# A change to a kernel

A Trainium2 kernel in raw Bass. Each change is traced through the code before it is run; then its result is given, and at the end why.

## The inputs

From the reference program:

~~~python
kernel_name = 'mk_cond_seq_d1_seqx_r4_7206e9'
~~~

The reference program's inputs, by name, type and shape:

~~~text
x: float32 [16, 256, 256]
cond_1024: float32 [16, 256]
L0_cond_W_ada: float32 [256, 256]
L0_cond_b_ada: float32 [256]
L0_cond_ln1_g: float32 [256]
L0_cond_ln1_b: float32 [256]
L0_cond_Wqkv: float32 [3072, 256]
L0_cond_qn_g: float32 [64]
L0_cond_qn_b: float32 [64]
L0_cond_kn_g: float32 [64]
L0_cond_kn_b: float32 [64]
L0_cond_Wout: float32 [256, 1024]
L0_cond_mlp_g: float32 [256]
L0_cond_mlp_b: float32 [256]
L0_cond_Wgate: float32 [8, 256]
L0_cond_fc1s: float32 [8, 1024, 256]
L0_cond_b1s: float32 [8, 1024]
L0_cond_fc2s: float32 [8, 256, 1024]
L0_cond_b2s: float32 [8, 256]
~~~

## The kernel

This version passes the check below. Parts that the changes do not touch are left out, as marked.

~~~python
import numpy as np
import concourse.bass as bass
from concourse import mybir
from contextlib import ExitStack
F32 = mybir.dt.float32
F32R = mybir.dt.float32r
BF16 = mybir.dt.bfloat16
I32 = mybir.dt.int32
U32 = mybir.dt.uint32
ALU = mybir.AluOpType
ACT = mybir.ActivationFunctionType
AX = mybir.AxisListType
P = 128
B, N, D = 16, 256, 256
H, HD = 16, 64
# ... lines 16 to 18 left out
EPS = 1e-5
TT = N // P
DC = D // P
HC = DD // P
UNITS = H // 2
GU = UNITS // 2
# ... lines 25 to 33 left out
FIRST_LOOPED, LAST_LOOPED = 2, B - 3
# ... lines 35 to 39 left out
def batch_slots(b):
    cur, nxt, prv = 0 <= b < B, b + 1 < B, 1 <= b <= B
# ... lines 42 to 46 left out
    if nxt:
        out += [(1, 2, "xT", "act")]
    return sorted(out)
def make_counts():
# ... lines 51 to 55 left out
    for b in range(-1, B + 1):
        cur, nxt, prv = 0 <= b < B, b + 1 < B, 1 <= b <= B
        for hp, pos, name, who in batch_slots(b):
            key = (hp, pos)
            hit("slot", b, key)
# ... lines 61 to 65 left out
            if name in ("q", "k"):
                hit("chunk", b, key)
        for hp, live in ((0, cur or b < 0), (4, nxt or prv)):
            if live:
                hit("newton", b, hp)
        for kind, live in (("x_loaded", nxt), ("xr_loaded", cur), ("tok_stored", prv)):
# ... lines 72 to 79 left out
COUNTS = make_counts()
def through(kind, b, key):
    if isinstance(b, int):
        return COUNTS[kind, b, key]
    first, second = COUNTS[kind, FIRST_LOOPED, key], COUNTS[kind, FIRST_LOOPED + 1, key]
    step = second - first
    assert COUNTS[kind, LAST_LOOPED, key] == first + step * (LAST_LOOPED - FIRST_LOOPED)
    return b * step + (first - step * FIRST_LOOPED)
# ... lines 88 to 94 left out
    who1, c1 = COUNTS["free", bi + 1, key]
    who0, c0 = COUNTS["free", bi - 1, key]
    assert who0 == who1 == who and c1 - count == count - c0
    return who, b * (c1 - count) + (count - (c1 - count) * bi)
def slot_bank(b, key):
# ... lines 100 to 105 stand in the diff
    return min(b + 2, B) if isinstance(b, int) else b + 2
def rows_before(b, hp):
    if hp == 0:
        return 0
    return b - 1
# ... lines 111 to 117 left out
def over_batches(eng, batch):
    batch(-1, cur=False, nxt=True, prv=False)
    batch(0, cur=True, nxt=True, prv=False)
    batch(1, cur=True, nxt=True, prv=True)
    with eng.Fori(FIRST_LOOPED, LAST_LOOPED + 1) as b:
        batch(b, cur=True, nxt=True, prv=True)
    batch(B - 2, cur=True, nxt=True, prv=True)
    batch(B - 1, cur=True, nxt=False, prv=True)
    batch(B, cur=False, nxt=False, prv=True)
def build(nc, x, condT, w_adaT, vecs, w_qk, w_vT, w_outT, w_gateT, experts, b2s, consts, out):
    ctx = ExitStack()
    with ctx:
# ... lines 130 to 134 left out
        def sem(name):
            return ctx.enter_context(nc.semaphore(name))
# ... lines 137 to 153 left out
        NH = 4 * GU * 2
        tok = sb("tok", [P, TT, D])
        xh2 = sb("xh2", [P, TT, D])
        var = sb("var", [P, NH + 4])
        log_var = sb("log_var", [P, NH + 4])
        guess = sb("guess", [P, NH + 4])
# ... lines 160 to 164 left out
        mv = sb("mv", [P, 4, 2])
# ... lines 166 to 179 left out
        xr_sb = sb("xr_sb", [P, TT, D])
# ... lines 181 to 188 left out
        ssum = sb("ssum", [P, NH])
        V = [sb(f"V{i}", [P, TT, GW]) for i in range(2)]
        qkT = [sb(f"qkT{i}", [P, 2 * N]) for i in range(2)]
        qk_hi = [sb(f"qk_hi{i}", [P, 2 * N], F32R) for i in range(2)]
        qk_lo = [sb(f"qk_lo{i}", [P, 2 * N], F32R) for i in range(2)]
        m = [sb(f"m{i}", [P, 2 * TT]) for i in range(2)]
        prob = [sb(f"prob{i}", [P, 2 * TT * N]) for i in range(2)]
        row_sum = [sb(f"row_sum{i}", [P, 2 * TT]) for i in range(2)]
        inverse = [sb(f"inverse{i}", [P, 2 * TT]) for i in range(2)]
        probT = sb("probT", [P, 2 * TT * N])
# ... lines 199 to 261 left out
        ch = [ps(f"ch{i}", [P, 512]) for i in range(2)]
        mx = ps("mx", [P, 1024])
        sc = ps("sc", [P, 1024])
# ... lines 265 to 273 left out
        xr_in = sem("xr_in")
# ... lines 275 to 283 left out
        wv_hi_ready = sem("wv_hi_ready")
        wqk_lo_ready = sem("wqk_lo_ready")
        wv_lo_ready = sem("wv_lo_ready")
        ones_ready = sem("ones_ready")
        qk_transposed = sem("qk_transposed")
# ... lines 289 to 294 stand in the diff
        normalised = sem("normalised")
        prob_transposed = sem("prob_transposed")
        probT_ready = sem("probT_ready")
        q_evacuated = sem("q_evacuated")
        q_vec_ready = sem("q_vec_ready")
        o_hi_ready = sem("o_hi_ready")
        lo_ready = sem("lo_ready")
        o_split = sem("o_split")
        wo_ready = sem("wo_ready")
        slot_filled = sem("slot_filled")
        act_read = sem("act_read")
        dve_read = sem("dve_read")
        chunk_summed = sem("chunk_summed")
        var_ready = sem("var_ready")
        log_var_done = sem("log_var_done")
        guess_ready = sem("guess_ready")
        rstd_ready = sem("rstd_ready")
        inverse_ready = sem("inverse_ready")
        hT_split = sem("hT_split")
        qn_ready = sem("qn_ready")
        qn_others_ready = sem("qn_others_ready")
# ... lines 316 to 319 left out
        free_sem = {"act": act_read, "dve": dve_read}
# ... lines 321 to 391 left out
        HALF = CAP // 2
# ... lines 393 to 445 left out
        def phase23_pool(pool, refine):
# ... lines 447 to 449 left out
            pool.wait_ge(row_out, B * 16)
            pool.wait_ge(tok_out, B * 16)
# ... lines 452 to 462 left out
            for e in range(E):
# ... lines 464 to 467 left out
                for k in range(KT):
                    pool.wait_ge(y_ready, e * KT + k + 1)
                    nc.gpsimd.indirect_dma_start(
# ... lines 471 to 473 left out
                        compute_op=ALU.add).then_inc(scattered, 16)
            pool.wait_ge(scattered, 16 * KT * E)
        def phase23_scalar(act, power_guess):
            power_guess(B - 1, 4, 1)
            act.wait_ge(logits_ready, 1)
            nc.scalar.activation(gates[:, :, :], gates[:, :, :], ACT.Exp).then_inc(exp_done, 1)
            def split_w1(pair, par):
                act.wait_ge(fc_in[par], (pair + 1) * 16)
                nc.scalar.activation(flat(w1_hi), raw_w(par)[0], ACT.Copy).then_inc(w1_hi_ready, 1)
            def split_w2(par):
                nc.scalar.activation(flat(w2_hi[par]), raw_w(par)[1], ACT.Copy).then_inc(w2_hi_ready, 1)
            def tokens(e):
# ... lines 486 to 490 left out
                for dst in (gT_hi, gT):
                    for c in range(DC):
                        ins = nc.scalar.activation(dst[:, c, :], mx[:, c * CAP:(c + 1) * CAP], ACT.Identity,
                                                   bias=vec[:, MLP_B + c:MLP_B + c + 1], scale=vec[:, MLP_G + c:MLP_G + c + 1])
# ... lines 495 to 498 left out
            for h in range(2):
                half = slice(h * HALF, (h + 1) * HALF)
                act.wait_ge(first_transposed, h + 1)
                nc.scalar.activation(gT[:, 0, half], first_tokens[h][0], ACT.Identity,
                                     bias=vec[:, MLP_B:MLP_B + 1], scale=vec[:, MLP_G:MLP_G + 1]).then_inc(first_full, 1)
                act.wait_ge(first_full, h + 1)
                nc.scalar.activation(gT_hi[:, 0, half], gT[:, 0, half], ACT.Copy).then_inc(first_hi_ready, 1)
            act.wait_ge(b1_in, 16)
            def expert(e, pair, par):
                for hc in range(HC):
# ... lines 509 to 512 left out
                    nc.scalar.activation(yT[:, hc % 2, :], fc1_bank(e, hc), ACT.Gelu_apprx_tanh, bias=b1).then_inc(gelu_done, 1)
# ... lines 514 to 518 left out
        def phase23_tensor(pe):
# ... lines 520 to 558 left out
            def expert(e, pair, par):
                pe.wait_ge(w1_hi_ready, e + 1)
                w_lo_wait(pe, 1, e)
                first = isinstance(e, int) and e == 0
                if first:
                    for h in range(2):
                        half = slice(h * HALF, (h + 1) * HALF)
# ... lines 566 to 576 left out
                for hc in range(4 if first else 0, HC):
                    pe.wait_ge(gelu_done, hc - 3 if first and hc < 6 else e * HC + hc - 1)
# ... lines 579 to 602 left out
        def phase23_vector(dve, chain, last_rows):
            V_ = nc.vector
            thr_i = kept[:, 3:4].bitcast(I32)
            dve.wait_ge(dve_read, 3 * B)
# ... lines 607 to 612 left out
            V_.tensor_tensor(gates[:, :, :], gates[:, :, :], top3, ALU.mult).then_inc(gates_ready, 1)
# ... lines 614 to 663 left out
            V_.tensor_tensor(rank[:, :, :], rank_a[:, :, :], above[:, :, :], ALU.add).then_inc(rank_ready, 1)
# ... lines 665 to 700 left out
            for h in range(2):
                half = slice(h * HALF, (h + 1) * HALF)
                dve.wait_ge(first_transposed, h + 1)
                V_.tensor_scalar(gT[:, 1, half], first_tokens[h][1], vec[:, MLP_G + 1:MLP_G + 2], vec[:, MLP_B + 1:MLP_B + 2],
                                 ALU.mult, ALU.add).then_inc(first_other_full, 1)
                dve.wait_ge(first_other_full, h + 1)
                V_.tensor_copy(gT_hi[:, 1, half], gT[:, 1, half]).then_inc(first_other_hi, 1)
# ... lines 708 to 710 left out
                V_.tensor_tensor(gT_lo[:, 0, half], gT[:, 0, half], gT_hi[:, 0, half].bitcast(F32), ALU.subtract).then_inc(first_lo_ready, 1)
            def expert(e, pair, par):
# ... lines 713 to 730 left out
                for k in range(KT):
# ... lines 732 to 736 left out
                    V_.tensor_tensor(ysum[:, k % 2, :], fc2_bank[k], b2, ALU.add).then_inc(fc2_read, 1)
                    dve.wait_ge(fc2_read, e * KT + k + 1)
                    V_.tensor_scalar(yout[par][:, k, :], ysum[:, k % 2, :], w, None, ALU.mult).then_inc(y_ready, 1)
            over_experts(dve, expert)
        def times_rstd(eng, par, c):
            r = rstd[par][:, c * 8:(c + 1) * 8].rearrange("p (h o) -> p h o", o=1).to_broadcast([P, 8, HD])
            return eng.tensor_tensor(qn[par][:, c, :].rearrange("p (h d) -> p h d", d=HD),
                                     raw[:, c, :].rearrange("p (h d) -> p h d", d=HD), r, ALU.mult)
        def sync_batch(sp):
            need = Need(sp)
            def batch(b, cur, nxt, prv):
# ... lines 748 to 756 left out
                if cur:
                    src = (x[bass.ds(b, 1)].rearrange("o (t p) d -> p (o t) d", p=P)
                           if not isinstance(b, int) else x[b].rearrange("(t p) d -> p t d", p=P))
                    sp.dma_start(xr_sb[:, :, :], src).then_inc(xr_in, 16)
# ... lines 761 to 781 left out
        def _(pool):
            need = Need(pool)
            def refine(b, hp, extra=0):
                count = through("newton", b, hp) + extra
                n = NH + 4
                dst, v, y, a = rstd[1 if hp == 0 else 0][:, 0:n], var[:, 0:n], guess[:, 0:n], na[:, 0:n]
                need(guess_ready, count)
                nc.gpsimd.tensor_tensor(a, y, y, ALU.mult).then_inc(pool_step, 1)
                need(pool_step, count * 3 - 2)
                nc.gpsimd.tensor_tensor(a, a, v, ALU.mult).then_inc(pool_step, 1)
                need(pool_step, count * 3 - 1)
                nc.gpsimd.tensor_tensor(a, three_halves[:, 0:n], a, ALU.subtract).then_inc(pool_step, 1)
                need(pool_step, count * 3)
                need(qn_ready, b * 2 + (0 if hp == 0 else 1))
                need(qn_others_ready, (b * 2 + (0 if hp == 0 else 1)) * 2)
                need(xh_ready, xh_before(b, hp))
                need(xh2_ready, rows_before(b, hp) + extra)
                nc.gpsimd.tensor_tensor(dst, a, y, ALU.mult).then_inc(rstd_ready, 1)
# ... lines 800 to 803 left out
            nc.gpsimd.tensor_tensor(centring[:, :], centring[:, :], ident, ALU.add).then_inc(centring_ready, 1)
            refine(-1, 0)
            for c in range(DC):
                pool.wait_ge(wv_hi_ready, c + 1)
                ins = nc.gpsimd.tensor_tensor(w_lo[:, c, 2 * H * HD:], raw_v(c), w_hi[:, c, 2 * H * HD:].bitcast(F32), ALU.subtract)
                ins.then_inc(wv_lo_ready, 1)
            def scale(b, hp, c):
                g = b * 2 + (1 if hp == 0 else 2)
                par = 1 if hp == 0 else 0
                need(rstd_ready, through("newton", b, hp))
                need(qk_transposed, (g - 1) * GU)
                times_rstd(nc.gpsimd, par, c).then_inc(qn_others_ready, 1)
            def batch(b, cur, nxt, prv):
# ... lines 817 to 823 stand in the diff
                        nc.gpsimd.tensor_tensor(pr, pr, r, ALU.mult).then_inc(normalised, 1)
# ... lines 825 to 842 stand in the diff
        def _(act):
            need = Need(act)
            def power_guess(b, hp, extra=0):
                count = through("newton", b, hp) + extra
                n = NH + 4
                need(var_ready, count)
                need(rstd_ready, count - 1)
                nc.scalar.activation(log_var[:, 0:n], var[:, 0:n], ACT.Ln, scale=2.0).then_inc(log_var_done, 1)
                need(log_var_done, count)
                nc.scalar.activation(guess[:, 0:n], log_var[:, 0:n], ACT.Exp, scale=-0.5).then_inc(guess_ready, 1)
            nc.scalar.preload_act_table_set("natural_log_exp_and_others")
            power_guess(-1, 0)
            act.wait_ge(cond_in, 48)
            nc.scalar.activation(sig[:, :, :], condT_sb[:, :, :], ACT.Exp, scale=-1.0).then_inc(cond_exp_done, 1)
            def weights_high(g, a):
                for c in range(DC):
                    act.wait_ge(w_centred, (2 * g + a) * DC + c + 1)
                    nc.scalar.activation(split_qk(w_hi, g, a, c), centred_qk(a, c), ACT.Copy).then_inc(wqk_hi_ready, 1)
            def value_weights_high():
                act.wait_ge(wv_in, DC * 16)
                for c in range(DC):
                    nc.scalar.activation(w_hi[:, c, 2 * H * HD:], raw_v(c), ACT.Copy).then_inc(wv_hi_ready, 1)
            def chunk(b, hp, pos):
                key = (hp, pos)
                bank = ch[slot_bank(b, key)]
                name, t = CHUNKS[key]
                g = group_of(b, hp)
                need(slot_filled, through("slot", b, key))
                if name != "v":
                    c = 2 * t + pos
                    need(qn_ready if c < 2 else qn_others_ready, g if c < 2 else 2 * g)
                    nc.scalar.activation(raw[:, c, :], bank[:, :], ACT.Copy)
                    need(chunk_summed, through("chunk", b, key) - 2)
                    nc.scalar.activation(sq[c % 2][:, :], bank[:, :], ACT.Square).then_inc(act_read, 1)
                else:
                    need(attended, (g - 1) * GU)
                    nc.scalar.activation(V[1 if hp in ODD_STEPS else 0][:, t, :], bank[:, :], ACT.Copy).then_inc(act_read, 1)
            def shifted_rows(b):
                need(slot_filled, through("slot", b, (1, 2)))
                need(bias1_ready, 1)
                need(hT_split, b + 1)
                bank = ch[slot_bank(b, (1, 2))]
                for c in range(DC):
                    bias = (bias1[:, c, b + 1:b + 2] if isinstance(b, int) else bias1[:, c, bass.ds(b + 1, 1)])
                    ins = nc.scalar.activation(hT[:, c, :], bank[:, c * N:(c + 1) * N], ACT.Identity,
                                               bias=bias, scale=vec[:, LN1_G + c:LN1_G + c + 1])
# ... lines 889 to 894 stand in the diff
                    ahead = (cur and nxt) or (cur and hp < UNITS - 1) or (nxt and hp == UNITS - 1)
                    live = (hp, 0) in CHUNKS and (cur if hp < 2 else nxt)
                    if ahead:
                        need(qk_transposed, u + 2)
                        need(lo_ready, u)
                        if entry:
                            need(q_vec_ready, 1)
                        nc.scalar.activation(qkT[par][:, 0:N], pq[:, 0:N], ACT.Identity,
                                             bias=q_vec[:, 1:2], scale=q_vec[:, 0:1]).then_inc(q_evacuated, 1)
                    if hp == 0 and cur:
                        chunk(b - 1, UNITS - 1, 1)
                    if hp in (1, 4, 5) and (cur if hp <= 2 else nxt):
                        chunk(b, hp - 1, 1)
                    if entry and hp == 1:
                        weights_high(0, 0)
                        shifted_rows(b)
                    if entry and hp == 2:
                        weights_high(0, 1)
# ... lines 913 to 918 stand in the diff
                    if live and not values:
                        chunk(b, hp, 0)
                    if hp == 6 and prv:
# ... lines 922 to 927 stand in the diff
                            need(slot_filled, through("slot", b - 1, (6, 2)))
                        if hp == 6 and prv:
                            need(slot_filled, through("slot", b, (2, 0)))
# ... lines 931 to 956 stand in the diff
        def _(dve):
            need = Need(dve)
            chain = Chain(dve, dve_step)
            nc.vector.memset(mv[:, :, :], 1.0)
            chain(nc.vector.memset(var[:, :], 1.0))
            for r in range(2):
                for c in range(2):
                    nc.vector.memset(centring[r * HD:(r + 1) * HD, c * HD:(c + 1) * HD], -1.0 / HD if r == c else 0.0).then_inc(centring_parts, 1)
            def silu_of_condition():
                dve.wait_ge(cond_exp_done, 1)
                chain(nc.vector.tensor_scalar(sig[:, :, :], sig[:, :, :], 1.0, None, ALU.add))
                chain(nc.vector.reciprocal(sig[:, :, :], sig[:, :, :]))
                nc.vector.tensor_tensor(silu[:, :, :], sig[:, :, :], condT_sb[:, :, :], ALU.mult).then_inc(silu_ready, 1)
# ... lines 970 to 972 left out
                nc.vector.tensor_scalar(q_vec[:, :], vec[:, GQ:GQ + 2], -HD ** -0.5, None, ALU.mult).then_inc(q_vec_ready, 1)
            def shift():
                dve.wait_ge(shift_done, 1)
                for c in range(DC):
                    ins = nc.vector.tensor_scalar(bias1[:, c, :], av[:, c * B:(c + 1) * B], vec[:, B_ADA + c:B_ADA + c + 1],
                                                  vec[:, LN1_B + c:LN1_B + c + 1], ALU.add, ALU.add)
# ... lines 979 to 984 left out
            def split_wout(pair):
                dve.wait_ge(wsmall_in, 32)
                nc.vector.tensor_copy(wo_hi[:, pair, :], wo_sb[:, pair, :]).then_inc(wo_ready, 1)
                dve.wait_ge(wo_ready, 2 * pair + 1)
                nc.vector.tensor_tensor(wo_lo[:, pair, :], wo_sb[:, pair, :], wo_hi[:, pair, :].bitcast(F32), ALU.subtract).then_inc(wo_ready, 1)
            def row_stats(rows, at):
                for t in range(TT):
# ... lines 992 to 996 left out
                for t in range(TT):
                    ins = nc.vector.bn_aggr(mv[:, at + t, :], bn[:, at + t, :])
                chain(ins)
            def token_rows(b):
                need(rstd_ready, through("newton", b, 4))
                need(row_out, (b - 1) * 16)
                for t in range(TT):
                    ins = nc.vector.tensor_scalar(xh2[:, t, :], tok[:, t, :], mv[:, 2 + t, 0:1],
                                                  rstd[0][:, NH + 2 + t:NH + 3 + t], ALU.subtract, ALU.mult)
                ins.then_inc(xh2_ready, 1)
            def normalise(b, hp):
                g = b * 2 + (1 if hp == 0 else 2)
                need(rstd_ready, through("newton", b, hp))
                need(qk_transposed, (g - 1) * GU)
# ... lines 1011 to 1016 stand in the diff
                nc.vector.tensor_tensor(hT_lo[:, :, :], hT[:, :, :], hT_hi[:, :, :].bitcast(F32), ALU.subtract).then_inc(hT_split, 1)
            def input_rows(factors):
                for t in range(TT):
                    ins = nc.vector.tensor_scalar(xh[:, t, :], x_sb[:, t, :], mv[:, t, 0:1],
                                                  factors[:, NH + t:NH + t + 1], ALU.subtract, ALU.mult)
                ins.then_inc(xh_ready, 1)
            def last_stats():
                row_stats(tok, 2)
                nc.vector.tensor_scalar(var[:, NH + 2:NH + 4], mv[:, 2:4, 1], 0.5, 0.5 * EPS, ALU.mult, ALU.add).then_inc(var_ready, 1)
            def last_rows():
                need(row_out, (B - 1) * 16)
                need(rstd_ready, through("newton", B - 1, 4) + 1)
                for t in range(TT):
                    ins = nc.vector.tensor_scalar(xh2[:, t, :], tok[:, t, :], mv[:, 2 + t, 0:1],
                                                  rstd[0][:, NH + 2 + t:NH + 3 + t], ALU.subtract, ALU.mult)
                ins.then_inc(xh2_ready, 1)
            def head_sums(b, hp, pos):
                name, t = CHUNKS[hp, pos]
                c = 2 * t + pos
                need(act_read, through("act", b, (hp, pos)))
                nc.vector.tensor_reduce(ssum[:, c * 8:(c + 1) * 8],
                                        sq[c % 2][:, :].rearrange("p (h d) -> p h d", d=HD), AX.X, ALU.add).then_inc(chunk_summed, 1)
            need(x_in, 16)
            row_stats(x_sb, 0)
# ... lines 1041 to 1046 stand in the diff
                    need(prob_ready, u)
                    need(normalised, u - 2)
                    nc.vector.reciprocal(inverse[(hp - 1) % 2][:, :], row_sum[(hp - 1) % 2][:, :]).then_inc(inverse_ready, 1)
            def flat_rows(t):
                return t[:, :, :].rearrange("p t d -> p (t d)")
            def batch(b, cur, nxt, prv):
                last_entry = isinstance(b, int) and b == B
                entry = isinstance(b, int) and b < 0
                for hp in range(UNITS):
                    u = b * UNITS + hp
                    if entry and hp == 2:
                        silu_of_condition()
                        low_parts(0, 0)
                        shift()
                        split_rows(b)
                        low_parts(0, 1)
# ... lines 1063 to 1076 stand in the diff
                        normalise(b, 4)
                    if hp in (1, 4, 5) and (cur if hp < 2 else nxt):
# ... lines 1079 to 1110 stand in the diff
                        need(o_hi_ready, u - 1)
                        pair = (hp - 2) % UNITS
                        nc.vector.tensor_tensor(o_lo[:, pair, :], av[:, 0:N], o_hi[:, pair, :].bitcast(F32), ALU.subtract).then_inc(o_split, 1)
                    if hp in (0, 3, 4, 7) and (cur if hp < 2 else nxt):
                        head_sums(b, hp, 0)
# ... lines 1116 to 1118 left out
                    if hp == 4 and prv:
                        need(dve_read, through("dve", b, (2, 0)))
                        if last_entry:
# ... lines 1122 to 1124 left out
                    if hp == 6 and prv:
                        need(slot_filled, through("slot", b, (6, 1)))
                        dst = (logit[:, (b - 1) * TT:b * TT, :].rearrange("p t e -> p (t e)") if isinstance(b, int)
                               else logit[:, :, :].rearrange("p t e -> p (t e)")[:, bass.ds((b - 1) * TT * E, TT * E)])
                        nc.vector.tensor_copy(dst, ch[slot_bank(b, (6, 1))][:, 0:TT * E]).then_inc(dve_read, 1)
                    if hp == 6 and has_second(b):
                        need(rstd_ready, through("newton", b, 4))
                        if cur:
                            need(slot_filled, through("slot", b, (1, 2)))
                        else:
# ... lines 1135 to 1145 stand in the diff
                if not isinstance(b, int):
                    chain.base = (b - FIRST_LOOPED) * per
                batch(b, cur, nxt, prv)
                if not isinstance(b, int):
                    assert chain.n - before == per, chain.n - before
# ... lines 1151 to 1154 left out
        def _(pe):
# ... lines 1156 to 1168 left out
            for mc in range(DC):
                for c in range(DC):
                    ins = nc.tensor.matmul(av[:, mc * B:(mc + 1) * B], wada_sb[:, c, mc * P:(mc + 1) * P], silu[:, c, :],
# ... lines 1172 to 1174 left out
            def take_bank(b, key):
                free = bank_free(b, key)
                if free:
                    need(free_sem[free[0]], free[1])
                return ch[slot_bank(b, key)]
            def chunk(b, hp, pos):
                bank = take_bank(b, (hp, pos))
# ... lines 1182 to 1193 left out
                col = "qkv".index(name) * H * HD + (GW if hp in ODD_STEPS else 0)
# ... lines 1195 to 1197 left out
                ins.then_inc(slot_filled, 1)
            def scores(u, par):
                need(lo_ready, u + 1)
                need(prob_ready, u)
                for it in range(TT):
                    for q_part, k_part in ((qk_lo, qk_hi), (qk_hi, qk_lo), (qk_hi, qk_hi)):
                        for hh in range(2):
                            rows = slice(hh * HD, (hh + 1) * HD)
                            at = (hh * TT + it) * N
                            ins = nc.tensor.matmul(sc[:, at:at + N], q_part[par][rows, it * P:(it + 1) * P], k_part[par][rows, N:2 * N],
                                                   start=(q_part is qk_lo), stop=(q_part is qk_hi and k_part is qk_hi))
                ins.then_inc(scored, 1)
            def project(bank, pairs, last):
                for pair in pairs:
                    for t in range(TT):
                        ins = three_passes(bank[:, t * D:(t + 1) * D], o_hi[:, pair, t * P:(t + 1) * P], o_lo[:, pair, t * P:(t + 1) * P],
                                           wo_hi[:, pair, :], wo_lo[:, pair, :], pair % GU == 0 and t == 0, pair % GU == GU - 1 and t == TT - 1)
                if last:
                    ins.then_inc(slot_filled, 1)
            def transposed(bank, rows):
                for c in range(DC):
                    for t in range(TT):
# ... lines 1220 to 1225 stand in the diff
                    if isinstance(b, int) and b < 0 and hp == 2:
                        centre_weights(0, 1)
                    if isinstance(b, int) and b < 0 and hp == 5:
                        centre_weights(1, 0)
                        centre_weights(1, 1)
                    live = (hp, 0) in CHUNKS and (cur if hp < 2 else nxt)
                    behind = (cur and hp > 1) or (hp < 2 and prv)
# ... lines 1233 to 1238 stand in the diff
                                for it in range(TT):
                                    at = (hh * TT + it) * N + jt * P
                                    to = (hh * TT + jt) * N + it * P
                                    ins = nc.tensor.transpose(mx[:, to:to + P], pr[:, at:at + P], ident)
                        ins.then_inc(prob_transposed, 1)
                    if ahead:
                        gpar, i = ((hp + 1) // GU) % 2, (hp + 1) % GU
                        need(qn_ready, b * 2 + (hp + 1) // GU + 1)
                        need(qn_others_ready, 2 * (b * 2 + (hp + 1) // GU + 1))
                        need(qk_evacuated, u + 1)
                        for c, at in ((0, 0), (2, 1), (1, 2), (3, 3)):
                            ins = nc.tensor.transpose(pq[:, at * P:(at + 1) * P], qn[gpar][:, c, i * P:(i + 1) * P], ident)
                        ins.then_inc(qk_transposed, 1)
                    if live:
                        chunk(b, hp, 0)
                    if hp == 6 and prv:
# ... lines 1255 to 1261 stand in the diff
                            need(wo_ready, 2 * UNITS)
                        project(second, (4, 5), False)
                    if hp == 6 and cur:
                        first = take_bank(b, (6, 2))
                        need(o_split, u - 4)
                        if isinstance(b, int) and b == 0:
                            need(wo_ready, UNITS)
                        project(first, (0, 1), False)
                    filled = nxt or hp < 3
                    if cur and not filled:
# ... lines 1272 to 1277 stand in the diff
                        if i == 0:
                            need(act_read, through("act", b, (1, 1)) if hp == 6 else through("act", b, (0, 0)) - 1)
                        for jt in range(TT):
                            for hh in range(2):
                                at = (hh * TT + jt) * N
                                ins = nc.tensor.matmul(av[hh * HD:(hh + 1) * HD, 0:N], V[gpar][:, jt, i * P + hh * HD:i * P + (hh + 1) * HD],
                                                       probT[:, at:at + N], start=(jt == 0), stop=(jt == TT - 1))
                        ins.then_inc(attended, 1)
                    if cur and filled:
                        scores(u, hp % 2)
                    if live:
                        chunk(b, hp, 1)
                    if hp == 1 and nxt:
                        bank = take_bank(b, (1, 2))
                        need(xh_ready, b + 2)
                        transposed(bank, xh)
                    if hp == 6 and prv:
                        bank = ch[slot_bank(b, (6, 1))]
                        need(act_read, through("act", b, (6, 0)))
                        for t in range(TT):
                            for c in range(DC):
                                ins = nc.tensor.matmul(bank[:, t * E:(t + 1) * E], tokT[:, c, t * P:(t + 1) * P], wg_sb[:, c, :],
                                                       start=(c == 0), stop=(c == DC - 1))
# ... lines 1301 to 1307 stand in the diff
            over_batches(pe, batch)
            phase23_tensor(pe)
def kernel(**inputs):
    import concourse.bacc as bacc
    from concourse.bass_utils import run_bass_kernel_spmd
# ... lines 1313 to 1320 left out
    w_qk = np.ascontiguousarray(a["Wqkv"][:2 * H * HD].reshape(2, 2, GU, P, D).transpose(1, 0, 3, 2, 4)).reshape(4, P, GU * D)
# ... lines 1322 to 1329 left out
    arrays = {
# ... lines 1331 to 1335 left out
        "w_vT": by_partition(a["Wqkv"][2 * H * HD:].T),
# ... lines 1337 to 1344 left out
    out = nc.dram_tensor("out", (B, N, D), F32, kind="ExternalOutput").ap()
# ... lines 1346 to 1348 left out
~~~

## The check

Each version is built for the chip and then run in the instruction-level simulator with its race detector on. The run must end, and the outputs must be finite and agree with the reference within bounds. A version can fail by a data race, a semaphore race, a deadlock, NaN or inf, wrong values, a read of memory that it has not written, or a refusal by the build. The simulator fills memory that was never written with NaN and refuses most reads of bytes that still belong to an earlier tile.

## Change 1, to the kernel above

~~~diff
--- before.py
+++ after.py
@@ -100,6 +100,8 @@
     return COUNTS["bank", b if isinstance(b, int) else FIRST_LOOPED, key]
 def has_second(b):
     return not isinstance(b, int) or b + 2 < B
+def last_unit(b, hp):
+    return isinstance(b, int) and b == B - 1 and hp == UNITS - 1
 def xh_before(b, hp):
     if hp == 0:
         return 0
@@ -289,6 +291,8 @@
         qk_evacuated = sem("qk_evacuated")
         hi_ready = sem("hi_ready")
         max_ready = sem("max_ready")
+        first_max_ready = sem("first_max_ready")
+        probT_other_ready = sem("probT_other_ready")
         scored = sem("scored")
         prob_ready = sem("prob_ready")
         attended = sem("attended")
@@ -817,7 +821,7 @@
                 for hp in range(UNITS):
                     u = b * UNITS + hp
                     par = (hp + 1) % 2
-                    if (cur and hp > 0) or (hp == 0 and prv):
+                    if (cur and hp > 0) or (hp == 0 and prv and cur):
                         need(inverse_ready, u)
                         pr = prob[(hp - 1) % 2][:, :].rearrange("p (g n) -> p g n", n=N)
                         r = inverse[(hp - 1) % 2][:, :].rearrange("p (g o) -> p g o", o=1).to_broadcast([P, 2 * TT, N])
@@ -825,18 +829,21 @@
                     if hp == 1 and cur:
                         refine(b, 0)
                         scale(b, 0, 2)
-                    if hp == 5 and (nxt or prv) and not (isinstance(b, int) and b == B):
+                    entry = isinstance(b, int) and b < 0
+                    if hp == 5 and nxt:
                         refine(b, 4)
-                    if hp == 5 and nxt:
+                    if hp == 5 and nxt and not entry:
                         scale(b, 4, 2)
                     if hp == 2 and cur:
                         scale(b, 0, 3)
-                    if hp == (5 if isinstance(b, int) and b < 0 else 6) and nxt:
+                    if hp == 6 and nxt and not entry:
                         scale(b, 4, 3)
                     if (cur and nxt) or (cur and hp < UNITS - 1) or (nxt and hp == UNITS - 1):
                         need(hi_ready, u + 2)
                         need(scored, u)
                         nc.gpsimd.tensor_tensor(qk_lo[par][:, :], qkT[par][:, :], qk_hi[par][:, :].bitcast(F32), ALU.subtract).then_inc(lo_ready, 1)
+                    if hp == 5 and cur and not nxt:
+                        refine(b, 4)
             over_batches(pool, batch)
             phase23_pool(pool, refine)
         @block.scalar
@@ -889,6 +896,28 @@
                 ins.then_inc(act_read, 1)
             def batch(b, cur, nxt, prv):
                 entry = isinstance(b, int) and b < 0
+                drain = isinstance(b, int) and b == B
+                def split_high(u, par):
+                    need(qk_evacuated, u + 2)
+                    need(scored, u)
+                    nc.scalar.activation(qk_hi[par][:, :], qkT[par][:, :], ACT.Copy).then_inc(hi_ready, 1)
+                def other_transposed(u):
+                    need(prob_transposed, u - 1)
+                    need(attended, u - 2)
+                    nc.scalar.activation(probT[:, 512:1024], mx[:, 512:1024], ACT.Copy).then_inc(probT_other_ready, 1)
+                def exponentials(u, hp, first):
+                    if last_unit(b, hp) and first == 0:
+                        need(first_max_ready, 1)
+                    else:
+                        need(max_ready, u + 1)
+                    if first == 0:
+                        need(prob_transposed, u - 1)
+                        need(inverse_ready, u - 1)
+                    for g in range(first, first + TT):
+                        ins = nc.scalar.activation(prob[hp % 2][:, g * N:(g + 1) * N], sc[:, g * N:(g + 1) * N], ACT.Exp,
+                                                   bias=m[hp % 2][:, g:g + 1], scale=-1.0, accum_out=row_sum[hp % 2][:, g:g + 1])
+                    if first > 0:
+                        ins.then_inc(prob_ready, 1)
                 for hp in range(UNITS):
                     u = b * UNITS + hp
                     par = (hp + 1) % 2
@@ -913,6 +942,8 @@
                         value_weights_high()
                     if entry and hp == 5:
                         weights_high(1, 0)
+                        power_guess(b, 4)
+                        weights_high(1, 1)
                     if hp == 2 and nxt and not entry:
                         shifted_rows(b)
                     values = hp in (1, 5)
@@ -922,6 +953,13 @@
                         need(slot_filled, through("slot", b, (6, 0)))
                         nc.scalar.activation(tokT[:, :, :].rearrange("p c n -> p (c n)"),
                                              ch[slot_bank(b, (6, 0))][:, :], ACT.Copy).then_inc(act_read, 1)
+                    tail = cur and not nxt
+                    if tail and hp > 1 and ahead:
+                        split_high(u, par)
+                    if drain and hp < 2:
+                        other_transposed(u)
+                    if tail and hp == UNITS - 1:
+                        exponentials(u, hp, 0)
                     if (cur and hp > 1) or (hp < 2 and prv):
                         need(attended, u - 1)
                         if hp == 2 and prv:
@@ -931,26 +969,20 @@
                         nc.scalar.activation(o_hi[:, (hp - 2) % UNITS, :], av[:, 0:N], ACT.Copy).then_inc(o_hi_ready, 1)
                     if live and values:
                         chunk(b, hp, 0)
-                    if ahead:
-                        need(qk_evacuated, u + 2)
-                        need(scored, u)
-                        nc.scalar.activation(qk_hi[par][:, :], qkT[par][:, :], ACT.Copy).then_inc(hi_ready, 1)
+                    if ahead and not (tail and hp > 1):
+                        split_high(u, par)
                     if hp == 1 and cur:
                         power_guess(b, 0)
-                    if hp == 5 and (nxt or prv) and not (isinstance(b, int) and b == B):
+                    if hp == 5 and nxt and not entry:
                         power_guess(b, 4)
-                    if entry and hp == 5:
-                        weights_high(1, 1)
                     if live and values:
                         chunk(b, hp, 1)
+                    if cur and not (tail and hp == UNITS - 1):
+                        exponentials(u, hp, 0)
                     if cur:
-                        need(max_ready, u + 1)
-                        need(prob_transposed, u - 1)
-                        need(inverse_ready, u - 1)
-                        for g in range(2 * TT):
-                            ins = nc.scalar.activation(prob[hp % 2][:, g * N:(g + 1) * N], sc[:, g * N:(g + 1) * N], ACT.Exp,
-                                                       bias=m[hp % 2][:, g:g + 1], scale=-1.0, accum_out=row_sum[hp % 2][:, g:g + 1])
-                        ins.then_inc(prob_ready, 1)
+                        exponentials(u, hp, TT)
+                    if tail and hp == 5:
+                        power_guess(b, 4)
             over_batches(act, batch)
             phase23_scalar(act, power_guess)
         @block.vector
@@ -1011,6 +1043,13 @@
                 for c in range(2):
                     ins = times_rstd(nc.vector, 1 if hp == 0 else 0, c)
                 ins.then_inc(qn_ready, 1)
+            def normalise_first():
+                need(rstd_ready, through("newton", -1, 4))
+                for c in range(2):
+                    ins = times_rstd(nc.vector, 0, c)
+                ins.then_inc(qn_ready, 1)
+                for c in range(2, 4):
+                    times_rstd(nc.vector, 0, c).then_inc(qn_others_ready, 1)
             def split_rows(b):
                 need(act_read, through("act", b, (1, 2)))
                 chain(nc.vector.tensor_copy(hT_hi[:, :, :], hT[:, :, :]))
@@ -1041,6 +1080,23 @@
             nc.vector.tensor_scalar(var[:, NH:NH + 2], mv[:, 0:2, 1], 0.5, 0.5 * EPS, ALU.mult, ALU.add).then_inc(var_ready, 1)
             need(rstd_ready, 1)
             input_rows(rstd[1])
+            def variances(b, hp):
+                need(rstd_ready, through("newton", b, hp - 1) - 1)
+                if hp == 5:
+                    ins = nc.vector.tensor_scalar(var[:, NH:NH + 4], mv[:, :, 1], 0.5, 0.5 * EPS, ALU.mult, ALU.add)
+                if hp == 1 or not isinstance(b, int) or b + 1 < B:
+                    need(chunk_summed, through("chunk", b, (hp - 1, 1)))
+                    ins = nc.vector.tensor_scalar(var[:, 0:NH], ssum[:, :], 0.5 / HD, 0.5 * EPS, ALU.mult, ALU.add)
+                ins.then_inc(var_ready, 1)
+            def first_projection(b):
+                need(slot_filled, through("slot", b, (6, 2)))
+                need(xr_in, (b + 1) * 16)
+                nc.vector.tensor_tensor(flat_rows(xr_sb), flat_rows(xr_sb), ch[slot_bank(b, (6, 2))][:, :], ALU.add).then_inc(dve_read, 1)
+            def last_probabilities(u):
+                need(inverse_ready, u)
+                for g in range(2 * TT):
+                    ins = nc.vector.tensor_scalar(prob[1][:, g * N:(g + 1) * N], prob[1][:, g * N:(g + 1) * N], inverse[1][:, g:g + 1], None, ALU.mult)
+                ins.then_inc(normalised, 1)
             def inverses(b, hp, cur, prv):
                 if (cur and hp > 0) or (hp == 0 and prv):
                     u = b * UNITS + hp
@@ -1063,14 +1119,24 @@
                     if (cur and hp > 1) or (hp < 2 and prv):
                         need(prob_transposed, u - 1)
                         need(attended, u - 2)
-                        nc.vector.tensor_copy(probT[:, :], mx[:, :]).then_inc(probT_ready, 1)
-                    rows_first = hp in (2, 6, 7)
+                        half = 512 if last_entry else 1024
+                        nc.vector.tensor_copy(probT[:, 0:half], mx[:, 0:half]).then_inc(probT_ready, 1)
+                    rows_first = (hp == 2 and prv) or (hp in (6, 7) and nxt)
+                    tail = cur and not nxt
                     if not rows_first:
                         inverses(b, hp, cur, prv)
                     if (cur and nxt) or (cur and hp < UNITS - 1) or (nxt and hp == UNITS - 1):
                         need(q_evacuated, u + 2)
                         nc.vector.tensor_scalar(qkT[(hp + 1) % 2][:, N:2 * N], pq[:, N:2 * N], vec[:, GK:GK + 1], vec[:, BK:BK + 1],
                                                 ALU.mult, ALU.add).then_inc(qk_evacuated, 1)
+                    if entry and hp == UNITS - 1:
+                        split_wout(0)
+                        split_wout(1)
+                    if last_entry and hp == 0:
+                        last_probabilities(u)
+                        first_projection(b - 1)
+                    if last_entry and hp == 1:
+                        token_rows(b - 1)
                     if hp == 2 and cur:
                         normalise(b, 0)
                     if hp == 6 and nxt and not entry:
@@ -1079,32 +1145,33 @@
                         head_sums(b, hp - 1, 1)
                     if hp == 0 and cur:
                         head_sums(b - 1, UNITS - 1, 1)
-                    if (hp == 1 and cur) or (hp == 5 and (nxt or prv) and not last_entry):
-                        need(rstd_ready, through("newton", b, hp - 1) - 1)
-                        if hp == 5:
-                            nc.vector.tensor_scalar(var[:, NH:NH + 4], mv[:, :, 1], 0.5, 0.5 * EPS, ALU.mult, ALU.add)
-                        if cur if hp == 1 else nxt:
-                            need(chunk_summed, through("chunk", b, (hp - 1, 1)))
-                        ins = nc.vector.tensor_scalar(var[:, 0:NH], ssum[:, :], 0.5 / HD, 0.5 * EPS, ALU.mult, ALU.add)
-                        ins.then_inc(var_ready, 1)
+                    if (hp == 1 and cur) or (hp == 5 and nxt):
+                        variances(b, hp)
                     if hp == 3 and prv:
                         need(slot_filled, through("slot", b, (2, 0)))
                         need(dve_read, through("dve", b - 1, (6, 2)))
                         need(tok_out, (b - 1) * 16)
                         need(xh2_ready, b - 1)
                         nc.vector.tensor_tensor(flat_rows(tok), flat_rows(xr_sb), ch[slot_bank(b, (2, 0))][:, :], ALU.add).then_inc(dve_read, 1)
-                    if hp == 7 and cur:
-                        need(slot_filled, through("slot", b, (6, 2)))
-                        need(xr_in, (b + 1) * 16)
-                        nc.vector.tensor_tensor(flat_rows(xr_sb), flat_rows(xr_sb), ch[slot_bank(b, (6, 2))][:, :], ALU.add).then_inc(dve_read, 1)
-                    if hp == 7 and prv and not last_entry:
+                    if hp == 7 and cur and nxt:
+                        first_projection(b)
+                    if hp == 7 and prv and nxt:
                         token_rows(b)
                     if rows_first:
                         inverses(b, hp, cur, prv)
+                    if isinstance(b, int) and b == 0 and hp > 2:
+                        split_wout(hp)
                     if cur:
                         need(scored, u + 1)
                         need(prob_ready, u - 1)
-                        nc.vector.tensor_reduce(m[hp % 2][:, :], sc[:, :].rearrange("p (g n) -> p g n", n=N), AX.X, ALU.min).then_inc(max_ready, 1)
+                        if last_unit(b, hp):
+                            for g, done in ((0, first_max_ready), (TT, max_ready)):
+                                nc.vector.tensor_reduce(m[hp % 2][:, g:g + TT], sc[:, g * N:(g + TT) * N].rearrange("p (g n) -> p g n", n=N),
+                                                        AX.X, ALU.min).then_inc(done, 1)
+                        else:
+                            nc.vector.tensor_reduce(m[hp % 2][:, :], sc[:, :].rearrange("p (g n) -> p g n", n=N), AX.X, ALU.min).then_inc(max_ready, 1)
+                    if tail and hp == 5:
+                        variances(b, hp)
                     if hp == 2 and nxt and not entry:
                         split_rows(b)
                     if (cur and hp > 1) or (hp < 2 and prv):
@@ -1135,11 +1202,11 @@
                             need(slot_filled, through("slot", -1, (1, 2)))
                         input_rows(rstd[0])
                     if entry and hp == 5:
-                        normalise(b, 4)
                         low_parts(1, 0)
+                        normalise_first()
                         low_parts(1, 1)
-                    if isinstance(b, int) and b == 0:
-                        split_wout(hp)
+                    if isinstance(b, int) and b == 0 and hp == 0:
+                        split_wout(2)
             per = 5
             def counted(b, cur, nxt, prv):
                 before = chain.n
@@ -1220,6 +1287,7 @@
                         ins = nc.tensor.transpose(bank[:, c * N + t * P:c * N + (t + 1) * P], rows[:, t, c * P:(c + 1) * P], ident)
                 ins.then_inc(slot_filled, 1)
             def batch(b, cur, nxt, prv):
+                drain = isinstance(b, int) and b == B
                 for hp in range(UNITS):
                     u = b * UNITS + hp
                     ahead = (cur and nxt) or (cur and hp < UNITS - 1) or (nxt and hp == UNITS - 1)
@@ -1233,6 +1301,8 @@
                     if behind:
                         need(normalised, u - 1)
                         need(probT_ready, u - 2)
+                        if drain and hp == 1:
+                            need(probT_other_ready, 1)
                         pr = prob[hp % 2]
                         for hh in range(2):
                             for jt in range(TT):
@@ -1255,7 +1325,16 @@
                         bank = take_bank(b, (6, 0))
                         need(dve_read, through("dve", b, (2, 0)))
                         transposed(bank, tok)
-                    if hp == 2 and prv:
+                    if drain and hp == 1:
+                        second = take_bank(b, (2, 0))
+                        need(o_split, u - 4)
+                        project(second, (4,), False)
+                    if drain and hp == 2:
+                        need(o_split, u - 3)
+                        project(second, (5,), False)
+                        need(o_split, u - 1)
+                        project(second, (6,), False)
+                    elif hp == 2 and prv:
                         second = take_bank(b, (2, 0))
                         need(o_split, u - 4)
                         if isinstance(b, int) and b == 1:
@@ -1272,6 +1351,8 @@
                         scores(u, hp % 2)
                     if behind:
                         need(probT_ready, u - 1)
+                        if drain:
+                            need(probT_other_ready, hp + 1)
                         need(o_split, u - 2)
                         i = (hp - 2) % GU
                         gpar = ((hp - 2) // GU) % 2
@@ -1301,7 +1382,7 @@
                         ins.then_inc(slot_filled, 1)
                     if hp == 2 and prv:
                         need(o_split, u - 2)
-                        project(second, (6, 7), True)
+                        project(second, (7,) if drain else (6, 7), True)
                     if hp == 6 and cur:
                         need(o_split, u - 2)
                         project(first, (2, 3), True)
~~~

### Trace

1. Hunks in order.
- `last_unit` is true for b=15, hp=7. New semaphores are `first_max_ready` and `probT_other_ready`.
- Pool: the normalise at hp=0 now needs `cur`. `refine(b,4)` moves to the end of hp=5 for the tail b=15. Entry `scale(b,4,·)` is dropped.
- ACT: `split_high`, `other_transposed` (`mx[:,512:1024]` to `probT`) and `exponentials` in halves are added. `power_guess(·,4)` moves at entry and tail.
- DVE: `normalise_first`, `variances`, `first_projection` and `last_probabilities` are added. The `probT` copy is halved in the drain b=16. `rows_first`, `token_rows`, `split_wout` and the last min-reduce are changed.
- PE: the drain waits on `probT_other_ready`. `project(second,…)` is split over hp=1 and hp=2.

2. Constants: TT=2, UNITS=8, GU=4, B=16. u=8b+hp, so tail u=120..127 and drain u=128, 129, 130.

3. Pool `normalised`. The drop affects only b=16, hp=0. Pool ends at 127 (units 0..126). DVE `last_probabilities(128)` waits `inverse_ready` 128, its own reciprocal, because `rows_first` is false at hp=0. It scales `prob[1]` with `inverse[1]`, which is unit 127, parity 1, and raises the count to 128. Can the two incrementers cross? DVE `inverses` at u=128 waits only `normalised` 126. Increment 127 comes from Pool at u=127, after `inverse_ready` 127. Increment 128 follows `prob_ready` 128, the exps of unit 127. Those wait `prob_transposed` 126, which needs `normalised` 126 only. PE at u=128 waits `need(normalised, u - 1)` = 127 and then transposes `prob[0]`, unit 126, scaled by Pool.

4. Is any printed wait ordering Pool's increment 127 before DVE's? At drain hp=0 DVE first does `need(prob_transposed, u - 1)` = 127 for the `probT` copy. Transpose number k happens at u=k+1, so 127 is PE's transpose at u=128. That one waited `normalised` 127 when only Pool could have supplied it. `last_probabilities` comes later in DVE's stream, so the order is fixed and step 3's question closes.

5. Drain `mx` banks. DVE reads columns 0:512 and ACT reads 512:1024. These are 2 KiB each, so separate banks. The Trainium skill, "PSUM — Partial Sum Buffer", says two engines collide only on one bank and quadrant, so this pair is clean. PE's overwrite of `mx` at u=129 waits `probT_ready` 127 and `probT_other_ready` 1. The AV matmuls wait `probT_other_ready` hp+1. ACT's write to `probT` waits `attended` u-2, as DVE's does. For a cycle check: ACT at u=128 needs `prob_transposed` 127, which needs DVE's copy at u=127 and Pool's normalise, and neither depends on ACT at u=128.

6. Last-unit `sc`. g·N for g=0,1 lies in bank 0 and g=2,3 in bank 1. ACT's first half waits `first_max_ready` 1 and reads bank 0 while DVE reduces bank 1. The second half waits `max_ready` 128, which keeps its count. ACT at u=127 runs the first half, then `o_hi` with `attended` 126, then the second half. PE in the tail runs `scores` before AV when `not filled`, and AV at u=127 needs `probT_ready` 126 from DVE's first item at u=127, so no cycle forms. `prob_ready` rides on the second half's last activation and totals 128.

7. Tail `split_high` moved earlier. It waits `qk_evacuated` u+2 from DVE at u. Before that, DVE needs `prob_transposed` u-1, `attended` u-2, `q_evacuated` u+2 and, where `inverses` comes first, `prob_ready` u and `normalised` u-2, all produced earlier in ACT's stream, by PE or by Pool. `scored` u belongs to unit u-1. Each wait can be met.

8. Tail Newton chain. DVE `variances(15,5)` follows the reduce at u=125. ACT `power_guess` follows its exps, and Pool `refine` follows `qk_lo`. `refine` needs `qn_ready` 31, `qn_others_ready` 62 and `xh2_ready` 14. With the entry group contributing 1 and 2, the totals after b=15, hp=2 are 1+16+15=32 and 64. `xh2_ready` reaches 14 at b=14. For b=15 `variances` writes only `var[:, NH:NH+4]`, with the increment on it. The other columns keep finite values from hp=1.

9. `token_rows(15)` moves to drain hp=1. It needs `rstd_ready` of (15,4) and `row_out` 224, and it raises `xh2_ready` to 15. It reads `tok` of batch 14 and `mv[:,2:4]`. `tok` is rewritten at drain hp=3 after `need(xh2_ready, b - 1)` = 15, which closes that write-after-read. The `row_out` stores are issued in lines left out.

10. `first_projection(15)` moves from b=15 hp=7 to drain hp=0. Does this reorder `dve_read`? Between the two points DVE has no other `dve_read` increment, since the others sit at hp=3 and hp=6. Who reuses bank (15,(6,2))? At b=16 no chunk is live, so the next takers of the two `ch` banks are (2,0) and (6,0) through `take_bank`. The move of `take_bank(16,(2,0))` to hp=1 waits at most on this read or on an earlier one. DVE reaches it at u=128 after `slot_filled` from PE at u=126 and `prob_ready` 128, with nothing from PE at u=129. The `xr_sb` reload exists only for `cur`. The slot table itself is left out.

11. Drain projection. `o_split` count n covers units 0..n-1, so pair p of batch 15 needs 121+p. Pair 4 waits 129-4=125, pair 5 waits 127 (126 needed), pair 6 waits 129-… here `u - 3` at u=130 is 127 and `u - 1` is 129.

12. Step 11 must be resolved. DVE increments `o_split` at each u from 2 to 129, which gives a total of 128 by that count, and 129 would never be reached. Compare the passing line `need(o_split, u - 2)` = 128 before `project(second, (6, 7))`. Pair 7 needs 128, which matches a total of 128. Likewise `need(o_split, u - 4)` at hp=2 gives 126 for pairs 4 and 5, and at hp=6 `u - 4` = 8b+2 covers pairs 0 and 1. These agree if `o_split` is incremented once per unit.

13. Is there any extra increment? The one printed is under `(cur and hp > 1) or (hp < 2 and prv)`. That gives b=0 six, b=1..15 eight each (120) and b=16 two, so 128 in all. At entry `cur` and `prv` are false. AV's `need(o_split, u - 2)` fits too: the split at u-1 is number u-2. The new line in `if drain and hp == 2:` is `need(o_split, u - 1)` with u=16·8+2=130, so PE waits for 129. No printed phase-2/3 line increments `o_split`, and DVE cannot reach phase 2/3 anyway: at drain hp=3 it waits `slot_filled` for (16,(2,0)), which PE raises only after `project(second, (7,), True)`, behind the stuck wait.

14. Accumulation flags: `start` falls on pair 4 with t=0 and `stop` on pair 7. Both survive the split.

15. Entry. ACT `power_guess(-1,4)` needs `var_ready` from DVE `variances(-1,5)`, which precedes `low_parts(1,0)` and `normalise_first`. `weights_high(1,1)` follows it and feeds `low_parts(1,1)`, last in DVE's hp=5, so no cycle appears. `normalise_first` supplies 1 and 2, the counts of the removed Pool scales. `split_wout` runs 0, 1 at entry, 2 at b=0 hp=0 and 3..7 at hp=3..7, so `wo_ready` 2·pair+1 stays in order. PE's wait for 8 at u=6 is met at DVE hp=3.

16. Weighing. The race suspicions of steps 3 to 10 closed on printed waits. The wait for `o_split` 129 against a total of 128 is unsatisfiable on every schedule. PE should stall at drain hp=2, DVE behind it on `slot_filled`, and the run is forecast to end in a deadlock.

Verdict before the run: it deadlocks (chance of passing: 3 in 100).

### Result

The version deadlocked.

~~~text
DeadlockException: Deadlock detected!
simulate(): machine quiescent with 33 timeline(s) still parked — deadlock:
  core 0 I-128: parked on SemWait { wait: SyncWait { sync_type: semaphore, id: 145, ant_name: Some("dve_read"), wait_mode: sem_ge_imm, wait_value: Some(47), wait_reg: None }, receive_overhead_ns: 0 }
  core 0 I-1986: parked on SemWait { wait: SyncWait { sync_type: semaphore, id: 143, ant_name: Some("slot_filled"), wait_mode: sem_ge_imm, wait_value: Some(271), wait_reg: None }, receive_overhead_ns: 8 }
  core 0 I-3358: parked on SemWait { wait: SyncWait { sync_type: semaphore, id: 143, ant_name: Some("slot_filled"), wait_mode: sem_ge_imm, wait_value: Some(270), wait_reg: None }, receive_overhead_ns: 11 }
  core 0 I-611: parked on SemWait { wait: SyncWait { sync_type: semaphore, id: 149, ant_name: Some("guess_ready"), wait_mode: sem_ge_imm, wait_value: Some(35), wait_reg: None }, receive_overhead_ns: 35 }
  core 0 I-6544: parked on SemWait { wait: SyncWait { sync_type: semaphore, id: 141, ant_name: Some("o_split"), wait_mode: sem_ge_imm, wait_value: Some(129), wait_reg: None }, receive_overhead_ns: 29 }
[cut]
~~~

## Trying a fix

Step 13 found this fault. The message's I-6544, parked on `o_split` 129, is PE's `u - 1` at u=130, against 128 increments. Pair 6 needs 127 by step 11, hence `u - 3`. The other printed `o_split` waits stay within 128.

~~~diff
--- before.py
+++ after.py
@@ -1333,5 +1333,5 @@
                         need(o_split, u - 3)
                         project(second, (5,), False)
-                        need(o_split, u - 1)
+                        need(o_split, u - 3)
                         project(second, (6,), False)
                     elif hp == 2 and prv:
~~~

At u=130, `u - 3` is 127, which DVE posts at u=128 after splitting pair 6; pair 7 keeps its wait for 128. Both counts exist, so PE can raise `slot_filled` and release the waiting engines. No count changes. The remaining risk is what the stall hid: the last `tok` update, the final Newton step and the left-out stores after drain hp=2. The printed waits there agree, so a pass is likely. Chance of passing: 91 in 100.

The patched version passed the check.

The run confirms that the wait for 129 alone deadlocked this check; the patched version was not run on a chip. The patch cures the fault: pair 6 waits for its own split, 127, and nothing of the change is given up. The new wait repeats the `need(o_split, u - 3)` before pair 5, so it adds no order. Pair 5 needs only 126, so that earlier line, kept from the change, could be `u - 4`.

## Why change 1 failed

The rule is that a wait for at least a count can end only if the increments of its semaphore add up to at least that count. It comes from the code: the one printed increment of `o_split` runs once per unit. Before the change, the waits of the last batch asked for at most `u - 2` at hp=2, which is exactly the total, and that protected these lines.

A chip would hang too: the Trainium skill, "Debugging Trainium Hangs", names unsatisfiable semaphore waits as a cause of hangs. A chip was not run.

The trace in hindsight. Steps 12 and 13 decided it, and their count holds.

Step 8's count holds: the entry gives 1, hp=2 of b=0..15 gives 16 and hp=6 of b=0..14 gives 15, so `qn_ready` stands at 32 and `qn_others_ready` at 64 after b=15, hp=2.

Step 10 rested on the left-out slot table and step 9 on left-out `row_out` stores. Step 13's guard on the increment is printed: it is the diff's context line directly above `need(o_hi_ready, u - 1)`. The trace named no second fault; the patched version keeps the code of steps 3 to 10, 14 and 15, which clears those doubts in the simulator only.

To carry over. When new waits such as `u - k` are added, as when a group of work is split up in a drain iteration, put in the last value of u and compare each wait with the total number of increments of that semaphore and with the count at which its operand is written.
